# A change to a kernel

A Trainium2 kernel in raw Bass. Each change is traced through the code before it is run; then its result is given, and at the end why.

## The inputs

The reference program's inputs, by name, type and shape:

~~~text
L0_attn_a_x: float32 [4, 256, 512]
L0_attn_a_Wqkv: float32 [512, 384]
L0_attn_a_bqkv: float32 [384]
L0_attn_a_Wo: float32 [128, 512]
L0_attn_a_bo: float32 [512]
L0_attn_b_wq: float32 [512, 512]
L0_attn_b_wk: float32 [512, 512]
L0_attn_b_wv: float32 [512, 512]
L0_attn_b_wo: float32 [512, 512]
L0_ffn_qweight: int32 [512, 256]
L0_ffn_scale: float32 [512, 1]
L0_ffn_zero: float32 [512, 1]
L0_ffn_bias: float32 [512]
~~~

## The kernel

This version passes the check below. Parts that the changes do not touch are left out, as marked.

~~~python
from contextlib import ExitStack
import numpy as np
import concourse.bass as bass
from concourse import mybir
F32 = mybir.dt.float32
F32R = mybir.dt.float32r
BF16 = mybir.dt.bfloat16
I32 = mybir.dt.int32
ALU = mybir.AluOpType
ACT = mybir.ActivationFunctionType
AX = mybir.AxisListType.X
P = 128
B, S, C = 4, 256, 512
NT = S // P
KT = C // P
DA = C // 4
H, HD = 32, 16
THETA = 10000.0
EPS = 1e-5
UH = P // HD
NU = B * KT
GH = 4
NG = UH // GH
Q_PARTS = (0, 0, 0, 1, 1, 2)
K_PARTS = (0, 1, 2, 0, 1, 0)
KROWS = HD * len(Q_PARTS)
SROWS = KROWS + 2
QK_SLOTS = 4
V_SLOTS = 3
MASKED = -1.0e30
TWO_ONES = float(np.uint32(0x3F803F80).view(np.float32))
RSQRT_MAGIC = float(0x5F3759DF - (1 << 30) - (1 << 22))
NEWTON = 3
STAT_LINKS = 5 + 2 * NEWTON
STAT_SLOTS = 2
STAT_PARTS = (range(0, 3), range(3, 6), range(6, 9), range(9, STAT_LINKS))
BANKS = 8
BANK = 512
def rope_tables():
    inv = 1.0 / THETA ** (np.arange(0, HD, 2)[:HD // 2].astype(np.float32) / HD)
    f = np.outer(np.arange(S), inv).astype(np.float32)
    pair = (np.arange(P) % HD) // 2
    sign = np.where(np.arange(P) % 2 == 0, -1.0, 1.0).astype(np.float32)
    cos = np.cos(f).T[pair]
    sin = np.sin(f).T[pair] * sign[:, None]
    return np.ascontiguousarray(np.stack([cos, sin], 1).astype(np.float32))
PROLOGUE = [
# ... lines 48 to 53 left out
    ("ET", 1), ("WA", 0), ("LN", 2, 0, 0), ("LN", 2, 0, 1), ("LN", 2, 0, 2), ("SA", 2), ("OA", 1),
    ("WB", 1, 1), ("LN", 2, 0, 3), ("WA", 1), ("WB", 2, 0), ("SM", 2), ("LN", 2, 1, 0), ("T", 1, 3),
    ("NORM", 2, 0), ("T", 2, 0), ("LN", 2, 1, 1), ("LN", 2, 1, 2), ("LN", 2, 1, 3), ("WB", 2, 1), ("ET", 2),
    ("F", 2, 0, 1), ("NORM", 2, 1), ("F", 2, 0, 0), ("LN", 3, 0, 0), ("LN", 3, 0, 1), ("QKV", 3),
    ("LN", 3, 0, 2), ("T", 2, 1), ("OA", 2), ("SA", 3), ("LN", 3, 0, 3), ("F", 2, 1, 1), ("WA", 2),
    ("NORM", 3, 0), ("SM", 3), ("F", 2, 1, 0), ("ET", 3), ("T", 3, 0), ("OA", 3), ("WA", 3), ("WB", 3, 0),
    ("LN", 2, 2, 0), ("LN", 2, 2, 1), ("LN", 2, 2, 2), ("LN", 2, 2, 3), ("WB", 3, 1), ("PROJ", 0),
    ("NORM", 2, 2), ("LN", 2, 3, 0), ("T", 2, 2), ("LN", 2, 3, 1), ("LN", 2, 3, 2), ("LN", 2, 3, 3),
    ("P1", 0), ("PROJ", 1), ("P2", 0), ("F", 2, 2, 0), ("NORM", 2, 3), ("P3", 0), ("P1", 1), ("LN", 3, 1, 0),
    ("T", 2, 3), ("PROJ", 2), ("P2", 1), ("LN", 3, 1, 1), ("VP", 0), ("F", 2, 2, 1), ("P1", 2), ("P3", 1),
    ("LN", 3, 1, 2), ("PROJ", 3), ("LN", 3, 1, 3), ("S", 0, 0), ("P2", 2), ("P1", 3), ("NORM", 3, 1),
    ("F", 2, 3, 1), ("P3", 2), ("P2", 3), ("S", 0, 1), ("F", 2, 3, 0), ("VP", 1), ("S", 1, 0), ("MT", 0),
    ("T", 3, 1), ("P3", 3), ("S", 1, 1),
]
BODY = [
    ("LN", 2, 3, 0, 3), ("WO", -1, 0, 1), ("LN", -1, 4, 0, 2), ("P2", 3, None), ("T", 1, 3, 0),
    ("P3", 3, None), ("PROJ", 4, None), ("MT", 1, None), ("S", 2, 0, None), ("T", -1, 4, 3),
    ("ST", 0, 0, None), ("PV", -1, 1, None), ("VP", 4, 0), ("WO", -1, 1, 1), ("LN", 2, 3, 1, 3),
    ("LN", -1, 4, 1, 2), ("P1", 4, None), ("VP", 4, 2), ("LN", -1, 4, 2, 2), ("LN", 2, 3, 2, 3),
    ("F", -1, 4, 0, 3), ("NRM", -1, None), ("ST", 0, 1, None), ("LN", -1, 4, 3, 2), ("LN", 2, 3, 3, 3),
    ("NORM", -1, 4, 2), ("DT", -1, 0), ("NORM", 2, 3, 3), ("S", 2, 1, None), ("PV", 0, 0, None),
    ("F", -1, 4, 1, 3),
]
TAIL = [
# ... lines 78 to 85 left out
BODY_UNITS = 13
# ... lines 87 to 106 left out
JOBS = {"WT": 1, "T": 2, "QKV": 2, "SA": 1, "ET": 1, "OA": 1, "WA": NT, "F": 1, "PROJ": 1, "VP": 1, "MT": 1,
        "PV": 1, "NRM": 1, "DT": 2, "WO": 1, "KEEP": 1}
def xn_slot(s, b):
    return (b % 2, b % 2, 1, 0)[s - 1]
def hybrid_block_kernel(nc, x, Wqkv, bqkv, Wo, bo, wq, wk, wv, wo, qweight, scale, zero, bias, rope, out):
    steps = schedule()
    count, nth = {}, {}
    for st in steps:
        nth[st] = count.get(st[0], 0)
        count[st[0]] = nth[st] + 1
    bank_of, before, owner, turn, scores_on = {}, {}, [None] * BANKS, 0, False
    taken_by_scores = []
    for st in steps:
# ... lines 120 to 127 left out
    def job_count(job):
        if job[0] == "VA":
            return nth[("SA", job[1])] + 1
        return nth[job[:-1]] * JOBS[job[0]] + job[-1] + 1
    def last_linear(s, b):
        return max((("F", s, b, t, 0) for t in range(NT)), key=job_count)
    xt_slot, xt_before, xn_before, holder, xn_holder = {}, {}, {}, {}, {}
    for st in steps:
# ... lines 136 to 145 left out
    def last_reader(job):
        return ("PROJ", job[1] * 2 + 1, 0) if job and job[0] == "VP" else job
    with ExitStack() as ctx:
        def sb(name, shape, dt, where=ctx):
            return where.enter_context(nc.sbuf_tensor(name, shape, dt))
        def sem(name):
            return ctx.enter_context(nc.semaphore(name))
        psum = ctx.enter_context(nc.psum_tensor("psum", [P, BANKS * BANK], F32))
        def bank(k, n=1):
            return psum[:, k * BANK:(k + n) * BANK]
        X = sb("X", [P, B, NT, C], F32)
# ... lines 157 to 162 left out
        XN = sb("XN", [P, 3, NT, C], F32)
# ... lines 164 to 166 left out
        ident = sb("ident", [P, P], F32)
# ... lines 168 to 187 left out
        EA = sb("EA", [P, 2, NT, S], F32, early)
# ... lines 189 to 191 left out
        sum_a = sb("sum_a", [P, 2, NT], F32, early)
        inv_a = sb("inv_a", [P, 2, NT], F32, early)
        early.close()
        QS = sb("QS", [P, QK_SLOTS, UH, S], BF16)
        KS = sb("KS", [P, QK_SLOTS, UH, S], BF16)
        table = sb("table", [P, 2, S], F32)
        E = sb("E", [P, 2, GH * 3 * P], F32)
        OU = sb("OU", [P, NG, S], F32)
        V = sb("V", [P, V_SLOTS, NT, 2 * UH, 2 * HD], F32)
        parts = sb("parts", [P, 2, 3, 2 * S], BF16)
        SH = sb("SH", [P, 2, 2 * S], F32)
        CC = sb("CC", [P, 2, 2 * S], F32)
        nmax = sb("nmax", [P, 2, NT, UH], F32)
        mrow = sb("mrow", [UH, 2, 2, S], BF16)
        inv_o = sb("inv_o", [P, NG * NT * GH], F32)
        scratch = nc.dram_tensor("qk_parts", (2, 3, 2, P, S), BF16, kind="Internal").ap()
        made = {k: sem(f"made_{k}") for k in [*JOBS, "VA", "S", "ST"]}
        x_loaded = [sem(f"x_loaded{b}") for b in range(B)]
        wqkv_loaded, small_loaded, q_loaded = sem("wqkv_loaded"), sem("small_loaded"), sem("q_loaded")
        wo1_loaded, table_loaded = sem("wo1_loaded"), sem("table_loaded")
        staged = [sem(f"staged{m}") for m in range(4)]
        consts_ready, consts_cleared = sem("consts_ready"), sem("consts_cleared")
        ones_ready = sem("ones_ready")
# ... lines 215 to 218 left out
        xn_ready, bias_added = sem("xn_ready"), sem("bias_added")
        xh_ready, xl_ready = sem("xh_ready"), sem("xl_ready")
        qkv_ready, va_ready, nmax_a_ready = sem("qkv_ready"), sem("va_ready"), sem("nmax_a_ready")
        ea_ready, ea_normed, et_ready, oa_ready = sem("ea_ready"), sem("ea_normed"), sem("et_ready"), sem("oa_ready")
        resid_a, resid_f, resid_o = sem("resid_a"), sem("resid_f"), sem("resid_o")
        rope_parts, roped = sem("rope_parts"), sem("roped")
        part1_ready, rest1_ready, part2_ready, part3_ready = sem("part1"), sem("rest1"), sem("part2"), sem("part3")
        v_ready, max_ready, m1_ready, m2_ready = sem("v_ready"), sem("max_ready"), sem("m1_ready"), sem("m2_ready")
        exp_ready, masked, ou_ready, o_ready = sem("exp_ready"), sem("masked"), sem("ou_ready"), sem("o_ready")
        oh_ready, ol_ready = sem("oh_ready"), sem("ol_ready")
        parts_stored = [sem(f"parts_stored{i}") for i in range(2)]
        qk_loaded = [sem(f"qk_loaded{i}") for i in range(QK_SLOTS)]
        m_loaded = [sem(f"m_loaded{i}") for i in range(2)]
        out_done = sem("out_done")
# ... lines 233 to 237 left out
        def wait_job(eng, job):
            eng.wait_ge(made[job[0]], job_count(job))
        def projections_over(eng):
            eng.wait_ge(made["QKV"], 2 * B)
        def staging_over(eng):
            projections_over(eng)
            eng.wait_ge(wb_lo_ready, 2 * 4)
            eng.wait_ge(wf_ready, KT)
            eng.wait_ge(shift_ready, 1)
        def attention_over(eng):
            eng.wait_ge(resid_a, B * NT)
# ... lines 249 to 251 left out
        def rows(w):
            return w.rearrange("(k p) n -> p k n", p=P)
        def staging(m):
            return stage[:, m % 2, :].rearrange("p (k n) -> p k n", k=KT)
        block = ctx.enter_context(nc.Block())
        @block.sync
        def _(sp):
# ... lines 259 to 261 left out
            sp.dma_start(X[:, 1], x_v[1]).then_inc(x_loaded[1], 16)
            sp.dma_start(bqkv_c[:], bqkv_v, allow_slow_non_contiguous=True).then_inc(small_loaded, 16)
            sp.dma_start(scale_r[:], scale.rearrange("n a -> (n a)").partition_broadcast(P)).then_inc(small_loaded, 16)
            sp.dma_start(zero_r[:], zero.rearrange("n a -> (n a)").partition_broadcast(P)).then_inc(small_loaded, 16)
# ... lines 266 to 281 left out
            for st in steps:
                if st[0] == "P3":
                    u = st[1]
                    sp.wait_ge(part3_ready, u + 1)
                    if u >= 2:
                        sp.wait_ge(qk_loaded[(u - 2) % QK_SLOTS], 16 * 2 * len(Q_PARTS) * ((u - 2) // QK_SLOTS + 1))
                    sp.dma_start(scratch[u % 2].rearrange("c a d t -> d (c a) t"),
                                 parts[:, u % 2].rearrange("p c (a t) -> p (c a) t", a=2)
                                 ).then_inc(parts_stored[u % 2], 16)
                    sp.wait_ge(parts_stored[u % 2], 16 * (u // 2 + 1))
                    if u == 0:
                        staging_over(sp)
                    if u >= QK_SLOTS:
                        sp.wait_ge(made["ST"], nth[("ST", u - QK_SLOTS, NG - 1)] + 1)
                    for a, (stack, which) in enumerate(((QS, Q_PARTS), (KS, K_PARTS))):
                        for row, c in enumerate(which):
                            sp.dma_start(stack[row * HD:(row + 1) * HD, u % QK_SLOTS],
                                         scratch[u % 2, c, a].rearrange("(h d) t -> d h t", d=HD)
                                         ).then_inc(qk_loaded[u % QK_SLOTS], 16)
                if st[0] == "MT":
                    u = st[1]
                    sp.wait_ge(m2_ready, nth[st] + 1)
                    sp.wait_ge(m1_ready, nth[st] + 1)
                    for r in range(2):
                        sp.dma_start(QS[KROWS + r:KROWS + r + 1, u % QK_SLOTS], mrow[:, u % 2, r]
                                     ).then_inc(m_loaded[u % 2], 16)
                if st[0] == "F" and st[1] == 4:
                    b, t = st[2:]
                    sp.wait_ge(resid_f, nth[st] + 1)
# ... lines 311 to 313 left out
        def _(pool):
            links = [0]
            def link(ins):
                links[0] += 1
                ins.then_inc(pool_link, 1)
                pool.wait_ge(pool_link, links[0])
            nc.gpsimd.memset(ident[:], 0.0).then_inc(consts_cleared, 1)
            nc.gpsimd.memset(ident_h[:], 0.0).then_inc(consts_cleared, 1)
            nc.gpsimd.memset(tri[:], 0.0).then_inc(consts_cleared, 1)
            pool.wait_ge(consts_cleared, 3)
            for m in (ident, ident_h):
                nc.gpsimd.affine_select(out=m[:], in_=m[:], compare_op=ALU.not_equal, fill=1.0, base=0,
# ... lines 326 to 329 left out
            for st in steps:
                if st[0] in met and st[:2] != ("NORM", 3):
                    met[st[0]] += 1
                if st[0] == "NORM" and st[1] != 3:
                    s, b = st[1:]
                    pool.wait_ge(xn_ready, nth[st] + 1)
                    if s == 1 and b == 0:
                        pool.wait_ge(small_loaded, 16 * 5)
                    for t in range(NT):
                        nc.gpsimd.tensor_tensor(X[:, b, t], X[:, b, t], (bias_o if s == 1 else bias_f)[:], ALU.add
                                                ).then_inc(bias_added, 1)
                if st[0] == "WQ":
                    pool.wait_ge(wqkv_loaded, 16)
                    pool.wait_ge(wqkv_hi_ready, 1)
                    nc.gpsimd.tensor_tensor(wqkv_lo[:].rearrange("p k n -> p (k n)"), stage[:, 0, 0:KT * 3 * DA],
                                            wqkv_hi[:].bitcast(F32).rearrange("p k n -> p (k n)"), ALU.subtract
                                            ).then_inc(wqkv_lo_ready, 1)
                if st[0] == "WB":
                    m, part = st[1], slice(2 * st[2], 2 * st[2] + 2)
                    pool.wait_ge(staged[m], 16)
                    pool.wait_ge(wb_hi_ready, nth[st] + 1)
                    nc.gpsimd.tensor_tensor(wb_lo[:, m, part], staging(m)[:, part], wb_hi[:, m, part].bitcast(F32),
                                            ALU.subtract).then_inc(wb_lo_ready, 1)
                if st[0] == "PROJ":
                    u = st[1]
                    if u == 0:
                        pool.wait_ge(table_loaded, 16)
                    pool.wait_ge(rope_parts, u + 1)
                    sh = SH[:, u % 2].rearrange("p (a t) -> p a t", a=2)
                    link(nc.gpsimd.tensor_tensor(sh, sh, table[:, 1:2, :].to_broadcast((P, 2, S)), ALU.mult))
                    nc.gpsimd.tensor_tensor(SH[:, u % 2], SH[:, u % 2], CC[:, u % 2], ALU.add).then_inc(roped, 1)
                if st[0] == "VP" and st[1] == 0:
                    staging_over(pool)
                    attention_over(pool)
                    pool.wait_ge(bias_added, met["NORM"] * NT)
                    pool.wait_ge(wb_lo_ready, met["WB"])
                    if met["PROJ"]:
                        pool.wait_ge(roped, met["PROJ"])
                    if met["P1"]:
                        pool.wait_ge(rest1_ready, met["P1"])
                    nc.gpsimd.memset(KS[KROWS:P].bitcast(F32), TWO_ONES).then_inc(ones_ready, 1)
                    pool.wait_ge(ones_ready, 1)
                    nc.gpsimd.memset(V[:, :, :, :, HD:], 1.0).then_inc(ones_ready, 1)
                if st[0] == "P1":
                    u = st[1]
                    pool.wait_ge(roped, u + 1)
                    pool.wait_ge(part1_ready, u + 1)
                    nc.gpsimd.tensor_tensor(SH[:, u % 2], SH[:, u % 2], parts[:, u % 2, 0], ALU.subtract
                                            ).then_inc(rest1_ready, 1)
                if st[0] == "ST":
                    n = nth[st]
                    pool.wait_ge(exp_ready, n + 1)
                    for at, width in ((0, S), (GH * S, P)):
                        e = E[:, n % 2, at:at + GH * width].rearrange("p (h q) -> p h q", h=GH)[:, :, 0:P]
                        last = nc.gpsimd.affine_select(out=e, in_=e, compare_op=ALU.is_ge, fill=0.0, base=0,
                                                       pattern=[[0, GH], [1, P]], channel_multiplier=-1)
                    last.then_inc(masked, 1)
        @block.scalar
        def _(act):
            def copy(out_, in_):
                return nc.scalar.activation(out_, in_, ACT.Copy)
            for st in steps:
# ... lines 392 to 396 left out
                elif k == "WB":
                    m, part = st[1], slice(2 * st[2], 2 * st[2] + 2)
                    act.wait_ge(staged[m], 16)
                    copy(wb_hi[:, m, part], staging(m)[:, part]).then_inc(wb_hi_ready, 1)
                elif k == "WT":
                    wait_job(act, (*st, 0))
                    copy(wf[:, st[1]], bank(bank_of[(*st, 0)])).then_inc(wf_ready, 1)
                elif k == "NORM":
                    s, b = st[1:]
# ... lines 406 to 456 left out
                elif k == "ET":
                    b = st[1]
                    wait_job(act, (*st, 0))
                    if b >= 2:
                        wait_job(act, ("OA", b - 2, 0))
                    copy(ETs[:, b % 2].rearrange("p k q -> p (k q)"), bank(bank_of[(*st, 0)])).then_inc(et_ready, 1)
                elif k == "OA":
                    b = st[1]
                    wait_job(act, (*st, 0))
                    if b >= 2:
                        wait_job(act, ("WA", b - 2, NT - 1))
                    copy(OTa[:, b % 2], bank(bank_of[(*st, 0)])[:, 0:S]).then_inc(oa_ready, 1)
                elif k == "P1":
                    u = st[1]
                    act.wait_ge(roped, u + 1)
                    if u >= 2:
                        act.wait_ge(parts_stored[u % 2], 16 * (u // 2))
                    copy(parts[:, u % 2, 0], SH[:, u % 2]).then_inc(part1_ready, 1)
                elif k == "P2":
                    u = st[1]
                    act.wait_ge(rest1_ready, u + 1)
                    copy(parts[:, u % 2, 1], SH[:, u % 2]).then_inc(part2_ready, 1)
                elif k == "VP":
                    v = st[1]
                    wait_job(act, (*st, 0))
                    if v == 0:
                        act.wait_ge(ones_ready, 2)
                    if v >= V_SLOTS:
                        wait_job(act, ("PV", 2 * (v - V_SLOTS) + 1, NG - 1, 0))
                    copy(V[:, v % V_SLOTS, :, :, 0:HD],
                         bank(bank_of[(*st, 0)]).rearrange("p (t h d) -> p t h d", t=NT, d=HD)).then_inc(v_ready, 1)
                elif k == "MT":
                    u = st[1]
                    wait_job(act, (*st, 0))
                    if u >= 2:
                        act.wait_ge(m_loaded[u % 2], 32 * (u // 2))
                    copy(mrow[:, u % 2, 0], bank(bank_of[(*st, 0)])[0:UH, 0:S]).then_inc(m1_ready, 1)
                elif k == "ST":
                    n = nth[st]
# ... lines 496 to 502 left out
                elif k == "PV":
                    u, g = st[1:]
                    wait_job(act, (*st, 0))
                    if u:
                        wait_job(act, ("NRM", u - 1, 0))
                    copy(OU[:, g], bank(bank_of[(*st, 0)])[:, 0:S]).then_inc(ou_ready, 1)
                elif k == "DT":
                    b = st[1]
                    for j in range(2):
                        wait_job(act, (*st, j))
                        if j == 0:
                            wait_job(act, ("WO", b - 1, NT - 1, 0) if b else last_linear(2, B - 1))
                        copy(XT_hi[:, 1, 2 * j:2 * j + 2].rearrange("p k n -> p (k n)"), bank(bank_of[(*st, j)])
                             ).then_inc(oh_ready, 1)
        @block.vector
        def _(dve):
# ... lines 519 to 524 left out
            def link(ins):
                links[0] += 1
                ins.then_inc(dve_link, 1)
                dve.wait_ge(dve_link, links[0])
            def add_residual(job, b, t, sem_):
                wait_job(dve, job)
                nc.vector.tensor_tensor(X[:, b, t], X[:, b, t], bank(bank_of[job]), ALU.add).then_inc(sem_, 1)
            for st in steps:
                k = st[0]
                if k == "DQ":
# ... lines 535 to 539 left out
                    link(nc.vector.tensor_scalar(w[:, :, :, 1], q_int[:], 15, None, ALU.bitwise_and))
                    nc.vector.tensor_copy(staging(1), w_int).then_inc(unpacked, 1)
                    dve.wait_ge(small_loaded, 16 * 5)
                    nc.vector.scalar_tensor_tensor(shift_r[:], zero_r[:], -1.0, scale_r[:], ALU.mult, ALU.mult
# ... lines 544 to 588 left out
                elif k == "T":
                    slot = xt_slot[st]
                    for j in range(2):
# ... lines 592 to 594 left out
                        nc.vector.tensor_tensor(XT_lo[:, slot, 2 * j:2 * j + 2].rearrange("p k n -> p (k n)"),
                                                bank(bank_of[(*st, j)]),
                                                XT_hi[:, slot, 2 * j:2 * j + 2].bitcast(F32).rearrange("p k n -> p (k n)"),
                                                ALU.subtract).then_inc(xl_ready, 1)
                elif k == "SA":
                    b = st[1]
# ... lines 601 to 620 left out
                elif k == "F":
# ... lines 622 to 628 left out
                    dve.wait_ge(row_shifted, nth[st] + 1)
                    nc.vector.tensor_tensor(X[:, b, t], X[:, b, t], prod, ALU.add).then_inc(resid_f, 1)
                elif k == "DT":
                    b = st[1]
                    for j in range(2):
                        dve.wait_ge(oh_ready, b * 2 + j + 1)
                        if j == 0:
                            wait_job(dve, ("WO", b - 1, NT - 1, 0) if b else last_linear(2, B - 1))
                        nc.vector.tensor_tensor(XT_lo[:, 1, 2 * j:2 * j + 2].rearrange("p k n -> p (k n)"),
                                                bank(bank_of[(*st, j)]),
                                                XT_hi[:, 1, 2 * j:2 * j + 2].bitcast(F32).rearrange("p k n -> p (k n)"),
                                                ALU.subtract).then_inc(ol_ready, 1)
                elif k == "WO":
                    add_residual((*st, 0), st[1], st[2], resid_o)
                elif k == "PROJ":
                    u = st[1]
                    if u == 0:
                        dve.wait_ge(table_loaded, 16)
                    wait_job(dve, (*st, 0))
                    if u >= 2:
                        dve.wait_ge(part3_ready, u - 1)
                        dve.wait_ge(roped, u - 1)
                    ps = bank(bank_of[(*st, 0)])
                    nc.vector.stream_shuffle(SH[:, u % 2], ps, [i ^ 1 for i in range(32)])
                    nc.vector.tensor_tensor(CC[:, u % 2].rearrange("p (a t) -> p a t", a=2),
                                            ps.rearrange("p (a t) -> p a t", a=2),
                                            table[:, 0:1, :].to_broadcast((P, 2, S)), ALU.mult
                                            ).then_inc(rope_parts, 1)
                elif k == "P3":
                    u = st[1]
                    dve.wait_ge(part2_ready, u + 1)
                    nc.vector.tensor_tensor(parts[:, u % 2, 2], SH[:, u % 2], parts[:, u % 2, 1], ALU.subtract
                                            ).then_inc(part3_ready, 1)
                elif k == "S":
                    u, g = st[1:]
                    dve.wait_ge(made["S"], nth[st] + 1)
                    if g == 0 and u >= 2:
                        wait_job(dve, ("MT", u - 2, 0))
                    nc.vector.tensor_reduce(nmax[:, u % 2, 0, g * GH:(g + 1) * GH],
                                            bank(0).rearrange("p (h k) -> p h k", h=GH), AX, ALU.max, negate=True)
                    nc.vector.tensor_reduce(nmax[:, u % 2, 1, g * GH:(g + 1) * GH],
                                            bank(1, 2).rearrange("p (h k) -> p h k", h=GH), AX, ALU.max, negate=True
                                            ).then_inc(max_ready, 1)
                elif k == "MT":
                    u = st[1]
                    dve.wait_ge(m1_ready, nth[st] + 1)
                    nc.vector.tensor_tensor(mrow[:, u % 2, 1], bank(bank_of[(*st, 0)])[0:UH, 0:S], mrow[:, u % 2, 0],
                                            ALU.subtract).then_inc(m2_ready, 1)
                elif k == "NRM":
                    u = st[1]
# ... lines 679 to 692 left out
        def _(pe):
            def take(job):
                if before[job]:
                    pe.wait_ge(released[before[job][0]], job_count(before[job]))
                return bank(bank_of[job])
            def three_pass(out_, stat, mov, first, last):
                nc.tensor.matmul(out_, stat[0], mov[1], start=first, stop=False)
                nc.tensor.matmul(out_, stat[1], mov[0], start=False, stop=False)
                return nc.tensor.matmul(out_, stat[0], mov[0], start=False, stop=last)
            scores_on = False
            for st in steps:
# ... lines 704 to 722 left out
                elif k == "T":
                    s, b = st[1:]
                    slot = xn_slot(s, b)
                    if nth[st] == 0:
                        pe.wait_ge(consts_ready, 3)
                    pe.wait_ge(xn_ready, nth[("NORM", s, b)] + 1)
                    for j in range(2):
                        ps = take((*st, j))
# ... lines 731 to 833 left out
                elif k == "S":
                    u, g = st[1:]
                    slot = u % QK_SLOTS
                    pe.wait_ge(qk_loaded[slot], 16 * 2 * len(Q_PARTS) * (u // QK_SLOTS + 1))
                    if not scores_on:
                        scores_on = True
                        for job in taken_by_scores:
                            pe.wait_ge(released[job[0]], job_count(job))
                    if nth[st]:
                        pe.wait_ge(max_ready, nth[st])
                    nc.tensor.matmul(bank(0).rearrange("p (h k) -> p h k", h=GH), ident_h[:],
                                     tri[:].unsqueeze(1).to_broadcast((P, GH, P)),
                                     start=True, stop=False, skip_group_check=True)
                    for half in range(2):
                        nc.tensor.matmul(bank(1 + half).rearrange("p (h k) -> p h k", h=2)[:, :, P:S], ident_h[:],
                                         tri[:].unsqueeze(1).to_broadcast((P, 2, P)),
                                         start=True, stop=False, skip_group_check=True)
                    for j in range(GH):
                        h = g * GH + j
                        nc.tensor.matmul(bank(0)[:, j * P:(j + 1) * P], QS[0:KROWS, slot, h, 0:P],
                                         KS[0:KROWS, slot, h, 0:P], start=False, stop=True, skip_group_check=True)
                        last = nc.tensor.matmul(bank(1, 2)[:, j * S:(j + 1) * S], QS[0:KROWS, slot, h, P:S],
                                                KS[0:KROWS, slot, h, :], start=False, stop=True, skip_group_check=True)
                    last.then_inc(made[k], 1)
                elif k == "MT":
                    u = st[1]
                    pe.wait_ge(max_ready, nth[("S", u, NG - 1)] + 1)
                    ps = take((*st, 0))
                    for t in range(NT):
                        last = nc.tensor.transpose(ps[0:UH, t * P:(t + 1) * P], nmax[:, u % 2, t], ident[:])
                    last.then_inc(made[k], 1)
                elif k == "ST":
                    u, g = st[1:]
                    slot = u % QK_SLOTS
                    if g == 0:
                        pe.wait_ge(m_loaded[u % 2], 32 * (u // 2 + 1))
                    if u == 0 and g == 0:
                        pe.wait_ge(ones_ready, 2)
                    if nth[st]:
                        pe.wait_ge(exp_ready, nth[st])
                    for j in range(GH):
                        h = g * GH + j
                        nc.tensor.matmul(bank(3, 2)[:, j * S:(j + 1) * S], KS[0:SROWS, slot, h, 0:P],
                                         QS[0:SROWS, slot, h, :], start=True, stop=True)
                        last = nc.tensor.matmul(bank(5)[:, j * P:(j + 1) * P], KS[0:SROWS, slot, h, P:S],
                                                QS[0:SROWS, slot, h, P:S], start=True, stop=True)
                    last.then_inc(made[k], 1)
                elif k == "PV":
                    u, g = st[1:]
# ... lines 883 to 886 left out
                    for kt in range(NT):
                        for j in range(GH):
                            v = V[:, (u // 2) % V_SLOTS, kt, (u % 2) * UH + g * GH + j]
                            at = j * S if kt == 0 else GH * S + j * P
                            last = nc.tensor.matmul(ps[j * 32:(j + 1) * 32, kt * P:S], v,
                                                    E[:, n % 2, at:at + S - kt * P],
                                                    start=kt == 0, stop=kt == NT - 1, skip_group_check=True)
                    last.then_inc(made[k], 1)
                elif k == "NRM":
# ... lines 896 to 926 left out
_INS = ["L0_attn_a_x", "L0_attn_a_Wqkv", "L0_attn_a_bqkv", "L0_attn_a_Wo", "L0_attn_a_bo", "L0_attn_b_wq",
        "L0_attn_b_wk", "L0_attn_b_wv", "L0_attn_b_wo", "L0_ffn_qweight", "L0_ffn_scale", "L0_ffn_zero",
        "L0_ffn_bias"]
def kernel(**inputs):
    import concourse.bacc as bacc
    from concourse.bass_utils import run_bass_kernel_spmd
    nc = bacc.Bacc("TRN2", target_bir_lowering=False, num_devices=1)
    arrays = {n: np.ascontiguousarray(inputs[n]) for n in _INS}
    arrays["rope_table"] = rope_tables()
    args = [nc.dram_tensor(n, a.shape, mybir.dt.from_np(a.dtype), kind="ExternalInput").ap()
            for n, a in arrays.items()]
    out = nc.dram_tensor("out", (B, S, C), F32, kind="ExternalOutput").ap()
    hybrid_block_kernel(nc, *args, out)
    r = run_bass_kernel_spmd(nc, [arrays], core_ids=[0])
    return r.results[0]["out"]
~~~

## The check

Each version is built for the chip and then run in the instruction-level simulator with its race detector on. The run must end, and the outputs must be finite and agree with the reference within bounds. A version can fail by a data race, a semaphore race, a deadlock, NaN or inf, wrong values, a read of memory that it has not written, or a refusal by the build. The simulator fills memory that was never written with NaN and refuses most reads of bytes that still belong to an earlier tile.

## Change 1, to the kernel above

~~~diff
--- before.py
+++ after.py
@@ -21,19 +21,21 @@
 NU = B * KT
 GH = 4
 NG = UH // GH
-Q_PARTS = (0, 0, 0, 1, 1, 2)
-K_PARTS = (0, 1, 2, 0, 1, 0)
-KROWS = HD * len(Q_PARTS)
+HALF = 64
+HP = UH // 2
+KROWS = HD * 3
 SROWS = KROWS + 2
+QK_LOADS = 12
+M_LOADS = 4
 QK_SLOTS = 4
 V_SLOTS = 3
 MASKED = -1.0e30
-TWO_ONES = float(np.uint32(0x3F803F80).view(np.float32))
 RSQRT_MAGIC = float(0x5F3759DF - (1 << 30) - (1 << 22))
 NEWTON = 3
 STAT_LINKS = 5 + 2 * NEWTON
 STAT_SLOTS = 2
 STAT_PARTS = (range(0, 3), range(3, 6), range(6, 9), range(9, STAT_LINKS))
+PAIRED = ((0, 0, 1), (1, 0, 0), (1, 1, 0), (0, 1, 1), (1, 0, 1), (0, 0, 0), (1, 1, 1), (0, 1, 0))
 BANKS = 8
 BANK = 512
 def rope_tables():
@@ -57,16 +59,16 @@
     ("F", 2, 0, 1), ("NORM", 2, 1), ("F", 2, 0, 0), ("LN", 3, 0, 0), ("LN", 3, 0, 1), ("QKV", 3),
     ("LN", 3, 0, 2), ("T", 2, 1), ("OA", 2), ("SA", 3), ("LN", 3, 0, 3), ("F", 2, 1, 1), ("WA", 2),
     ("NORM", 3, 0), ("SM", 3), ("F", 2, 1, 0), ("ET", 3), ("T", 3, 0), ("OA", 3), ("WA", 3), ("WB", 3, 0),
-    ("LN", 2, 2, 0), ("LN", 2, 2, 1), ("LN", 2, 2, 2), ("LN", 2, 2, 3), ("WB", 3, 1), ("PROJ", 0),
+    ("LN", 2, 2, 0), ("LN", 2, 2, 1), ("LN", 2, 2, 2), ("LN", 2, 2, 3), ("WB", 3, 1), ("KO",), ("PROJ", 0),
     ("NORM", 2, 2), ("LN", 2, 3, 0), ("T", 2, 2), ("LN", 2, 3, 1), ("LN", 2, 3, 2), ("LN", 2, 3, 3),
-    ("P1", 0), ("PROJ", 1), ("P2", 0), ("F", 2, 2, 0), ("NORM", 2, 3), ("P3", 0), ("P1", 1), ("LN", 3, 1, 0),
-    ("T", 2, 3), ("PROJ", 2), ("P2", 1), ("LN", 3, 1, 1), ("VP", 0), ("F", 2, 2, 1), ("P1", 2), ("P3", 1),
-    ("LN", 3, 1, 2), ("PROJ", 3), ("LN", 3, 1, 3), ("S", 0, 0), ("P2", 2), ("P1", 3), ("NORM", 3, 1),
-    ("F", 2, 3, 1), ("P3", 2), ("P2", 3), ("S", 0, 1), ("F", 2, 3, 0), ("VP", 1), ("S", 1, 0), ("MT", 0),
+    ("P1", 0), ("PROJ", 1), ("F", 2, 2, 0), ("NORM", 2, 3), ("P3", 0), ("P1", 1), ("LN", 3, 1, 0),
+    ("T", 2, 3), ("PROJ", 2), ("LN", 3, 1, 1), ("VP", 0), ("F", 2, 2, 1), ("P1", 2), ("P3", 1),
+    ("LN", 3, 1, 2), ("PROJ", 3), ("LN", 3, 1, 3), ("S", 0, 0), ("P1", 3), ("NORM", 3, 1),
+    ("F", 2, 3, 1), ("P3", 2), ("S", 0, 1), ("F", 2, 3, 0), ("VP", 1), ("S", 1, 0), ("MT", 0),
     ("T", 3, 1), ("P3", 3), ("S", 1, 1),
 ]
 BODY = [
-    ("LN", 2, 3, 0, 3), ("WO", -1, 0, 1), ("LN", -1, 4, 0, 2), ("P2", 3, None), ("T", 1, 3, 0),
+    ("LN", 2, 3, 0, 3), ("WO", -1, 0, 1), ("LN", -1, 4, 0, 2), ("T", 1, 3, 0),
     ("P3", 3, None), ("PROJ", 4, None), ("MT", 1, None), ("S", 2, 0, None), ("T", -1, 4, 3),
     ("ST", 0, 0, None), ("PV", -1, 1, None), ("VP", 4, 0), ("WO", -1, 1, 1), ("LN", 2, 3, 1, 3),
     ("LN", -1, 4, 1, 2), ("P1", 4, None), ("VP", 4, 2), ("LN", -1, 4, 2, 2), ("LN", 2, 3, 2, 3),
@@ -192,19 +194,19 @@
         sum_a = sb("sum_a", [P, 2, NT], F32, early)
         inv_a = sb("inv_a", [P, 2, NT], F32, early)
         early.close()
-        QS = sb("QS", [P, QK_SLOTS, UH, S], BF16)
-        KS = sb("KS", [P, QK_SLOTS, UH, S], BF16)
+        QS = sb("QS", [P, QK_SLOTS, HP, S], F32R)
+        KS = sb("KS", [P, QK_SLOTS, HP, S], F32R)
         table = sb("table", [P, 2, S], F32)
         E = sb("E", [P, 2, GH * 3 * P], F32)
         OU = sb("OU", [P, NG, S], F32)
         V = sb("V", [P, V_SLOTS, NT, 2 * UH, 2 * HD], F32)
-        parts = sb("parts", [P, 2, 3, 2 * S], BF16)
+        parts = sb("parts", [P, 2, 2 * S], F32R)
         SH = sb("SH", [P, 2, 2 * S], F32)
         CC = sb("CC", [P, 2, 2 * S], F32)
-        nmax = sb("nmax", [P, 2, NT, UH], F32)
-        mrow = sb("mrow", [UH, 2, 2, S], BF16)
+        nmax = sb("nmax", [P, 2, NT, 2, HP], F32)
+        mrow = sb("mrow", [UH, 2, 2, S], F32R)
         inv_o = sb("inv_o", [P, NG * NT * GH], F32)
-        scratch = nc.dram_tensor("qk_parts", (2, 3, 2, P, S), BF16, kind="Internal").ap()
+        scratch = nc.dram_tensor("qk_parts", (2, 2, 2, P, S), F32, kind="Internal").ap()
         made = {k: sem(f"made_{k}") for k in [*JOBS, "VA", "S", "ST"]}
         x_loaded = [sem(f"x_loaded{b}") for b in range(B)]
         wqkv_loaded, small_loaded, q_loaded = sem("wqkv_loaded"), sem("small_loaded"), sem("q_loaded")
@@ -222,7 +224,7 @@
         ea_ready, ea_normed, et_ready, oa_ready = sem("ea_ready"), sem("ea_normed"), sem("et_ready"), sem("oa_ready")
         resid_a, resid_f, resid_o = sem("resid_a"), sem("resid_f"), sem("resid_o")
         rope_parts, roped = sem("rope_parts"), sem("roped")
-        part1_ready, rest1_ready, part2_ready, part3_ready = sem("part1"), sem("rest1"), sem("part2"), sem("part3")
+        part_hi_ready, part_lo_ready = sem("part_hi"), sem("part_lo")
         v_ready, max_ready, m1_ready, m2_ready = sem("v_ready"), sem("max_ready"), sem("m1_ready"), sem("m2_ready")
         exp_ready, masked, ou_ready, o_ready = sem("exp_ready"), sem("masked"), sem("ou_ready"), sem("o_ready")
         oh_ready, ol_ready = sem("oh_ready"), sem("ol_ready")
@@ -282,29 +284,38 @@
             for st in steps:
                 if st[0] == "P3":
                     u = st[1]
-                    sp.wait_ge(part3_ready, u + 1)
+                    sp.wait_ge(part_lo_ready, u + 1)
                     if u >= 2:
-                        sp.wait_ge(qk_loaded[(u - 2) % QK_SLOTS], 16 * 2 * len(Q_PARTS) * ((u - 2) // QK_SLOTS + 1))
-                    sp.dma_start(scratch[u % 2].rearrange("c a d t -> d (c a) t"),
-                                 parts[:, u % 2].rearrange("p c (a t) -> p (c a) t", a=2)
+                        sp.wait_ge(qk_loaded[(u - 2) % QK_SLOTS], 16 * QK_LOADS * ((u - 2) // QK_SLOTS + 1))
+                    sp.dma_start(scratch[u % 2, 0].rearrange("a d t -> d a t"),
+                                 parts[:, u % 2].bitcast(F32).rearrange("p (a t) -> p a t", a=2)
                                  ).then_inc(parts_stored[u % 2], 16)
-                    sp.wait_ge(parts_stored[u % 2], 16 * (u // 2 + 1))
+                    sp.dma_start(scratch[u % 2, 1].rearrange("a d t -> d a t"),
+                                 SH[:, u % 2].rearrange("p (a t) -> p a t", a=2)
+                                 ).then_inc(parts_stored[u % 2], 16)
+                    sp.wait_ge(parts_stored[u % 2], 32 * (u // 2 + 1))
                     if u == 0:
                         staging_over(sp)
+                        sp.wait_ge(ones_ready, 1)
                     if u >= QK_SLOTS:
                         sp.wait_ge(made["ST"], nth[("ST", u - QK_SLOTS, NG - 1)] + 1)
-                    for a, (stack, which) in enumerate(((QS, Q_PARTS), (KS, K_PARTS))):
-                        for row, c in enumerate(which):
-                            sp.dma_start(stack[row * HD:(row + 1) * HD, u % QK_SLOTS],
-                                         scratch[u % 2, c, a].rearrange("(h d) t -> d h t", d=HD)
-                                         ).then_inc(qk_loaded[u % QK_SLOTS], 16)
+                    for half in range(2):
+                        at = half * HALF
+                        for a, (stack, which) in enumerate(((QS, (0, 0, 1)), (KS, (0, 1, 0)))):
+                            for row, c in enumerate(which):
+                                sp.dma_start(stack[at + row * HD:at + (row + 1) * HD, u % QK_SLOTS].bitcast(F32),
+                                             scratch[u % 2, c, a].rearrange("(h f d) t -> f d h t", f=2, d=HD)[half]
+                                             ).then_inc(qk_loaded[u % QK_SLOTS], 16)
                 if st[0] == "MT":
                     u = st[1]
                     sp.wait_ge(m2_ready, nth[st] + 1)
                     sp.wait_ge(m1_ready, nth[st] + 1)
-                    for r in range(2):
-                        sp.dma_start(QS[KROWS + r:KROWS + r + 1, u % QK_SLOTS], mrow[:, u % 2, r]
-                                     ).then_inc(m_loaded[u % 2], 16)
+                    for half in range(2):
+                        for r in range(2):
+                            row = half * HALF + KROWS + r
+                            sp.dma_start(QS[row:row + 1, u % QK_SLOTS].bitcast(F32),
+                                         mrow[half * HP:(half + 1) * HP, u % 2, r].bitcast(F32)
+                                         ).then_inc(m_loaded[u % 2], 16)
                 if st[0] == "F" and st[1] == 4:
                     b, t = st[2:]
                     sp.wait_ge(resid_f, nth[st] + 1)
@@ -358,24 +369,25 @@
                     sh = SH[:, u % 2].rearrange("p (a t) -> p a t", a=2)
                     link(nc.gpsimd.tensor_tensor(sh, sh, table[:, 1:2, :].to_broadcast((P, 2, S)), ALU.mult))
                     nc.gpsimd.tensor_tensor(SH[:, u % 2], SH[:, u % 2], CC[:, u % 2], ALU.add).then_inc(roped, 1)
+                if st[0] == "KO":
+                    staging_over(pool)
+                    nc.gpsimd.memset(KS[:].bitcast(F32), 1.0).then_inc(ones_ready, 1)
                 if st[0] == "VP" and st[1] == 0:
-                    staging_over(pool)
                     attention_over(pool)
                     pool.wait_ge(bias_added, met["NORM"] * NT)
                     pool.wait_ge(wb_lo_ready, met["WB"])
                     if met["PROJ"]:
                         pool.wait_ge(roped, met["PROJ"])
                     if met["P1"]:
-                        pool.wait_ge(rest1_ready, met["P1"])
-                    nc.gpsimd.memset(KS[KROWS:P].bitcast(F32), TWO_ONES).then_inc(ones_ready, 1)
+                        pool.wait_ge(part_lo_ready, met["P1"])
                     pool.wait_ge(ones_ready, 1)
                     nc.gpsimd.memset(V[:, :, :, :, HD:], 1.0).then_inc(ones_ready, 1)
                 if st[0] == "P1":
                     u = st[1]
                     pool.wait_ge(roped, u + 1)
-                    pool.wait_ge(part1_ready, u + 1)
-                    nc.gpsimd.tensor_tensor(SH[:, u % 2], SH[:, u % 2], parts[:, u % 2, 0], ALU.subtract
-                                            ).then_inc(rest1_ready, 1)
+                    pool.wait_ge(part_hi_ready, u + 1)
+                    nc.gpsimd.tensor_tensor(SH[:, u % 2].bitcast(F32R), SH[:, u % 2], parts[:, u % 2].bitcast(F32), ALU.subtract
+                                            ).then_inc(part_lo_ready, 1)
                 if st[0] == "ST":
                     n = nth[st]
                     pool.wait_ge(exp_ready, n + 1)
@@ -470,12 +482,8 @@
                     u = st[1]
                     act.wait_ge(roped, u + 1)
                     if u >= 2:
-                        act.wait_ge(parts_stored[u % 2], 16 * (u // 2))
-                    copy(parts[:, u % 2, 0], SH[:, u % 2]).then_inc(part1_ready, 1)
-                elif k == "P2":
-                    u = st[1]
-                    act.wait_ge(rest1_ready, u + 1)
-                    copy(parts[:, u % 2, 1], SH[:, u % 2]).then_inc(part2_ready, 1)
+                        act.wait_ge(parts_stored[u % 2], 32 * (u // 2))
+                    copy(parts[:, u % 2], SH[:, u % 2]).then_inc(part_hi_ready, 1)
                 elif k == "VP":
                     v = st[1]
                     wait_job(act, (*st, 0))
@@ -489,7 +497,7 @@
                     u = st[1]
                     wait_job(act, (*st, 0))
                     if u >= 2:
-                        act.wait_ge(m_loaded[u % 2], 32 * (u // 2))
+                        act.wait_ge(m_loaded[u % 2], 16 * M_LOADS * (u // 2))
                     copy(mrow[:, u % 2, 0], bank(bank_of[(*st, 0)])[0:UH, 0:S]).then_inc(m1_ready, 1)
                 elif k == "ST":
                     n = nth[st]
@@ -646,7 +654,7 @@
                         dve.wait_ge(table_loaded, 16)
                     wait_job(dve, (*st, 0))
                     if u >= 2:
-                        dve.wait_ge(part3_ready, u - 1)
+                        dve.wait_ge(parts_stored[u % 2], 32 * (u // 2))
                         dve.wait_ge(roped, u - 1)
                     ps = bank(bank_of[(*st, 0)])
                     nc.vector.stream_shuffle(SH[:, u % 2], ps, [i ^ 1 for i in range(32)])
@@ -654,20 +662,15 @@
                                             ps.rearrange("p (a t) -> p a t", a=2),
                                             table[:, 0:1, :].to_broadcast((P, 2, S)), ALU.mult
                                             ).then_inc(rope_parts, 1)
-                elif k == "P3":
-                    u = st[1]
-                    dve.wait_ge(part2_ready, u + 1)
-                    nc.vector.tensor_tensor(parts[:, u % 2, 2], SH[:, u % 2], parts[:, u % 2, 1], ALU.subtract
-                                            ).then_inc(part3_ready, 1)
                 elif k == "S":
                     u, g = st[1:]
                     dve.wait_ge(made["S"], nth[st] + 1)
                     if g == 0 and u >= 2:
                         wait_job(dve, ("MT", u - 2, 0))
-                    nc.vector.tensor_reduce(nmax[:, u % 2, 0, g * GH:(g + 1) * GH],
-                                            bank(0).rearrange("p (h k) -> p h k", h=GH), AX, ALU.max, negate=True)
-                    nc.vector.tensor_reduce(nmax[:, u % 2, 1, g * GH:(g + 1) * GH],
-                                            bank(1, 2).rearrange("p (h k) -> p h k", h=GH), AX, ALU.max, negate=True
+                    nc.vector.tensor_reduce(nmax[:, u % 2, 0, :, 2 * g:2 * g + 2],
+                                            bank(0).rearrange("p (f h k) -> p f h k", f=2, k=P), AX, ALU.max, negate=True)
+                    nc.vector.tensor_reduce(nmax[:, u % 2, 1, :, 2 * g:2 * g + 2],
+                                            bank(1, 2).rearrange("p (f h k) -> p f h k", f=2, k=S), AX, ALU.max, negate=True
                                             ).then_inc(max_ready, 1)
                 elif k == "MT":
                     u = st[1]
@@ -834,7 +837,7 @@
                 elif k == "S":
                     u, g = st[1:]
                     slot = u % QK_SLOTS
-                    pe.wait_ge(qk_loaded[slot], 16 * 2 * len(Q_PARTS) * (u // QK_SLOTS + 1))
+                    pe.wait_ge(qk_loaded[slot], 16 * QK_LOADS * (u // QK_SLOTS + 1))
                     if not scores_on:
                         scores_on = True
                         for job in taken_by_scores:
@@ -848,35 +851,38 @@
                         nc.tensor.matmul(bank(1 + half).rearrange("p (h k) -> p h k", h=2)[:, :, P:S], ident_h[:],
                                          tri[:].unsqueeze(1).to_broadcast((P, 2, P)),
                                          start=True, stop=False, skip_group_check=True)
-                    for j in range(GH):
-                        h = g * GH + j
-                        nc.tensor.matmul(bank(0)[:, j * P:(j + 1) * P], QS[0:KROWS, slot, h, 0:P],
-                                         KS[0:KROWS, slot, h, 0:P], start=False, stop=True, skip_group_check=True)
-                        last = nc.tensor.matmul(bank(1, 2)[:, j * S:(j + 1) * S], QS[0:KROWS, slot, h, P:S],
-                                                KS[0:KROWS, slot, h, :], start=False, stop=True, skip_group_check=True)
+                    for half, i, t in PAIRED:
+                        rows_ = slice(half * HALF, half * HALF + KROWS)
+                        at = (bank(0)[:, (2 * half + i) * P:(2 * half + i + 1) * P] if t == 0 else
+                              bank(1 + half)[:, i * S:(i + 1) * S])
+                        last = nc.tensor.matmul(at, QS[rows_, slot, 2 * g + i, t * P:(t + 1) * P],
+                                                KS[rows_, slot, 2 * g + i, 0:(t + 1) * P], start=False, stop=True,
+                                                skip_group_check=True)
                     last.then_inc(made[k], 1)
                 elif k == "MT":
                     u = st[1]
                     pe.wait_ge(max_ready, nth[("S", u, NG - 1)] + 1)
                     ps = take((*st, 0))
                     for t in range(NT):
-                        last = nc.tensor.transpose(ps[0:UH, t * P:(t + 1) * P], nmax[:, u % 2, t], ident[:])
+                        last = nc.tensor.transpose(ps[0:UH, t * P:(t + 1) * P],
+                                                   nmax[:, u % 2, t].rearrange("p f h -> p (f h)"), ident[:])
                     last.then_inc(made[k], 1)
                 elif k == "ST":
                     u, g = st[1:]
                     slot = u % QK_SLOTS
                     if g == 0:
-                        pe.wait_ge(m_loaded[u % 2], 32 * (u // 2 + 1))
+                        pe.wait_ge(m_loaded[u % 2], 16 * M_LOADS * (u // 2 + 1))
                     if u == 0 and g == 0:
                         pe.wait_ge(ones_ready, 2)
                     if nth[st]:
                         pe.wait_ge(exp_ready, nth[st])
-                    for j in range(GH):
-                        h = g * GH + j
-                        nc.tensor.matmul(bank(3, 2)[:, j * S:(j + 1) * S], KS[0:SROWS, slot, h, 0:P],
-                                         QS[0:SROWS, slot, h, :], start=True, stop=True)
-                        last = nc.tensor.matmul(bank(5)[:, j * P:(j + 1) * P], KS[0:SROWS, slot, h, P:S],
-                                                QS[0:SROWS, slot, h, P:S], start=True, stop=True)
+                    for half, i, t in PAIRED:
+                        rows_ = slice(half * HALF, half * HALF + SROWS)
+                        kt = 1 - t
+                        at = (bank(5)[:, (2 * half + i) * P:(2 * half + i + 1) * P] if kt else
+                              bank(3 + half)[:, i * S:(i + 1) * S])
+                        last = nc.tensor.matmul(at, KS[rows_, slot, 2 * g + i, kt * P:(kt + 1) * P],
+                                                QS[rows_, slot, 2 * g + i, kt * P:S], start=True, stop=True)
                     last.then_inc(made[k], 1)
                 elif k == "PV":
                     u, g = st[1:]
@@ -887,7 +893,8 @@
                     for kt in range(NT):
                         for j in range(GH):
                             v = V[:, (u // 2) % V_SLOTS, kt, (u % 2) * UH + g * GH + j]
-                            at = j * S if kt == 0 else GH * S + j * P
+                            fi = 2 * (j % 2) + j // 2
+                            at = fi * S if kt == 0 else GH * S + fi * P
                             last = nc.tensor.matmul(ps[j * 32:(j + 1) * 32, kt * P:S], v,
                                                     E[:, n % 2, at:at + S - kt * P],
                                                     start=kt == 0, stop=kt == NT - 1, skip_group_check=True)
~~~

### Trace

1. The diff, hunk by hunk.
- Constants: `KROWS` = 48, `SROWS` = 50, `HALF` = 64, `HP` = 4, `QK_LOADS` = 12, `M_LOADS` = 4, a `PAIRED` order; `TWO_ONES` goes.
- PROLOGUE and BODY: `("KO",)` added before `("PROJ", 0)`; every `P2` removed.
- Buffers: QS and KS become F32R `[P,4,4,256]`; `parts` loses its part axis; `nmax` and `scratch` are reshaped, and `mrow` becomes F32R.
- Semaphores: part_hi_ready and part_lo_ready replace four.
- sync: two stores per unit, twelve F32 loads, four mask-row loads.
- pool: KO memset of all KS; VP wait renamed; P1 writes the low part over SH.
- scalar: P1 writes high parts; P2 gone; MT count.
- vector: PROJ waits on parts_stored; P3 gone; S reductions by half.
- tensor: S, MT, ST and PV reindexed, with banks 0-5.

2. Space. QS was 4·8·256·2 = 16384 bytes and is 4·4·256·4 = 16384; KS likewise. `parts` goes 6144 → 4096 and `mrow` 2048 → 4096; `nmax` is equal. The total is unchanged. SH, CC and `nmax` move down 2048 bytes, SH into room that `parts` held. Whether an early tile reaches there depends on omitted allocation lines.

3. Which head sits where? The load `"(h f d) t -> f d h t"` with f=2, d=16 puts head 2h+f in half f, index h. S uses index 2g+i, so the head is 4g+2i+half, j = 2i+half. PV needs column block 2·half+i; `fi = 2 * (j % 2) + j // 2` gives j=0,1,2,3 → 0,2,1,3. ST writes `bank(3 + half)[:, i*S...]` and `bank(5)[:, (2*half+i)*P...]`, the same order. Closed.

4. Do maxima reach the right heads? Bank 0 splits as f=2, h=2, k=128; banks 1-2 as f=2, h=2, k=256. The output `nmax[..., :, 2*g:2*g+2]` has shape [P,2,2]. After the transpose, row f·4+h holds half f, index h. The loads take `mrow[half*HP:(half+1)*HP]`, 4×256 elements, into QS rows 48, 49, 112, 113, viewed as [1,4,256]. KO's ones fill those KS rows. Sizes match.

5. Products. Q parts (0,0,1) against K parts (0,1,0) give hi·hi, hi·lo and lo·hi. Rows 48 and 49 add the mask's high and low parts times 1.0. Only lo·lo is dropped, which is small, as in `three_pass`.

6. Do row tiles collide? The Trainium skill's PSUM page says that writes from different row tiles must not meet in one bank. S banks in `PAIRED` order are 1, 0, 0, 1, 2, 0, 2, 0, with halves 0,1,1,0,1,0,1,0. The overlap to fear is half 1's `(1,1,0)` against half 0's `(0,0,0)`, both in bank 0. Between them stand `(0,1,1)` on half 0 and `(1,0,1)` on half 1. Matmuls start and complete in program order per the TensorE page, and `(1,0,1)` needs the same rows as `(1,1,0)`, so bank 0's earlier write has streamed first. In streamed columns, half 0 runs 256, 256, 128, 128 and half 1 runs 128, 128, 256, 256: bank 0 belongs to half 1 in the first 256 and to half 0 from 512. ST mirrors this with banks 3, 5, 5, 3, 4, 5, 4, 5. The 128-row mask matmuls share rows with both halves.

7. Accumulation. Mask matmuls with start=True clear whole banks 0, 1, 2 before any product. In banks 1 and 2 columns 0:P of each head have clear bits, so start=False overwrites there and adds in P:S. ST's start=True clears bits only, and every ST product is a complete one.

8. Hi and lo. Scalar P1 waits `roped >= u+1`, reads SH, increments part_hi_ready; pool waits for it before overwriting SH, then increments part_lo_ready. Sync waits part_lo_ready, which implies both parts. PROJ u=2 rewrites `SH[:, 0]` after `parts_stored[0] >= 32`; the two stores of u=0 give exactly 32. u=3 waits 32 on the other semaphore; u=15 waits 224 = 32·7, met by units 1,3,…,13. A partial store cannot make up a full 32, because u+2 is issued only after u's total.

9. Could PROJ's new wait deadlock? PROJ 2 needs the store of P3 0, issued before sync's `staging_over` and `ones_ready` waits. PROJ 3 needs P3 1, listed earlier; sync reaches it once KO, also earlier, is done. In BODY, PROJ u+4 needs P3 u+2, in the preceding trip or in PROLOGUE. The waits point back in the schedule, so no cycle shows.

10. Counts. qk_loaded: 2·2·3 = 12 loads, 192 per unit, as before. m_loaded: 64 per unit; scalar at u=2 waits 64 and ST at u=0 waits 64. Unit u+2's DMA cannot start before scalar saw u complete. QS slot reuse at u=4 waits for ST of unit 0, and MT's DMA follows on sync.

11. KO's region. KO waits `staging_over`, then writes all four KS slots; the first loads wait `ones_ready >= 1`, and V's memset supplies the second increment. Could an attention tile still live in KS bytes? The old memset sat behind `attention_over` too, though old loads named only staging_over. `wb_lo_ready >= 8` follows scalar's WB 3,1, which is behind its ET 3 and OA 3 waits, so the early EA readers are done. WA 3's operands are not covered by that; their placement is in omitted lines. This remains unverified.

12. Operand legality. KS and QS slices start at partitions 0 and 64, with 48 or 50 rows. GpSimd touches SBUF only. DMA sides are both F32, with no cast. MT's `mrow[:, u % 2, 0]` is now F32R read without the `.bitcast(F32)` other subtractions carry. The Trainium skill says only that DMA reads a float32r source as float32; it does not settle a VectorE read. The bytes are 4-byte floats, so values are sound, but a builder objection is not excluded.

13. Schedule. P2 at offset 3 over 13 units covered 3 to 15, so TAIL owes none. KO is outside JOBS, so it makes no bank request on the printed lines; schedule() itself is omitted.

14. Forecast: the version should pass. The riskiest new access is the store of low parts from SH against the next stream_shuffle, closed by `dve.wait_ge(parts_stored[u % 2], 32 * (u // 2))`. Remaining doubts are KO's aliasing, a data race if real, and the unbitcast mrow read.

Verdict before the run: it passes the check (chance of passing: 77 in 100).

### Result

The version failed with a data race.

~~~text
PsumBankConflict: PSUM bank conflict (core 0): PE WRITE(psum) and the earlier PE WRITE(psum) both use PSUM bank 0, partitions 0-31, and nothing orders them: the earlier instruction is PE instruction #474 and engine PE is only synchronized with PE instructions through #468. PSUM collision: two Tensor Engine matmuls from different row tiles (stationary operands at SBUF partitions 64 and 0, tiling mode 64x128) write the same PSUM bank quadrant (partitions 0-127 and 0-127) without ordering. The PE array runs different row tiles of one tiling mode concurrently; on trn2 this is NRT error 1004 (PSUM_COLLISION) at 4 or more fp32 columns per matmul and silently wrong sums at 1-2 columns.
Prior Instruction I-2993 :  PE Matmult out=[dt.float32@psum_set+384:[[4096, 128], [1, 128]]] in=[dt.float32r@KS_set+262400:[[4096, 48], [1, 128]], dt.float32r@QS_set+262400:[[4096, 48], [1, 128]]] start_tensor_calc=False stop_tensor_calc=True tile_size=(64, 128) tile_position=(64, 0) 
Current Instruction I-2996 :  PE Matmult out=[dt.float32@psum_set:[[4096, 128], [1, 128]]] in=[dt.float32r@KS_set:[[4096, 48], [1, 128]], dt.float32r@QS_set:[[4096, 48], [1, 128]]] start_tensor_calc=False stop_tensor_calc=True tile_size=(64, 128) tile_position=(0, 0) 
~~~

## Trying a fix

In `S`, unit 0 or a multiple of four, group 0, `PAIRED` entry `(1, 1, 0)` is the message's earlier matmul, PE #474: rows from 64, bank 0, column (2·1+1)·128 = 384. Three entries later `(0, 0, 0)` writes column 0 of that bank from row 0. Disjoint columns still share bank and quadrants. PE is synchronized only through #468. Step 6 took queue order and streamed lengths for ordering, but different row tiles run concurrently. The change's half-and-`PAIRED` split set this off; full-order rows had no second row tile. `ST` repeats it in bank 5. A repair can make half 0 wait for half 1's completed writes. Separate banks would need four per stage, where each has three. A semaphore on `(1, 1, 0)`, awaited before `(0, 0, 0)`, covers both half-1 writes and leaves the rest paired.

~~~diff
--- before.py
+++ after.py
@@ -226,4 +226,5 @@
         rope_parts, roped = sem("rope_parts"), sem("roped")
         part_hi_ready, part_lo_ready = sem("part_hi"), sem("part_lo")
+        half_turned = sem("half_turned")
         v_ready, max_ready, m1_ready, m2_ready = sem("v_ready"), sem("max_ready"), sem("m1_ready"), sem("m2_ready")
         exp_ready, masked, ou_ready, o_ready = sem("exp_ready"), sem("masked"), sem("ou_ready"), sem("o_ready")
@@ -704,4 +705,5 @@
                 return nc.tensor.matmul(out_, stat[0], mov[0], start=False, stop=last)
             scores_on = False
+            turns = 0
             for st in steps:
                 k = st[0]
@@ -853,4 +855,6 @@
                                          start=True, stop=False, skip_group_check=True)
                     for half, i, t in PAIRED:
+                        if (half, i, t) == (0, 0, 0):
+                            pe.wait_ge(half_turned, turns)
                         rows_ = slice(half * HALF, half * HALF + KROWS)
                         at = (bank(0)[:, (2 * half + i) * P:(2 * half + i + 1) * P] if t == 0 else
@@ -859,4 +863,7 @@
                                                 KS[rows_, slot, 2 * g + i, 0:(t + 1) * P], start=False, stop=True,
                                                 skip_group_check=True)
+                        if (half, i, t) == (1, 1, 0):
+                            turns += 1
+                            last.then_inc(half_turned, 1)
                     last.then_inc(made[k], 1)
                 elif k == "MT":
@@ -878,4 +885,6 @@
                         pe.wait_ge(exp_ready, nth[st])
                     for half, i, t in PAIRED:
+                        if (half, i, t) == (0, 0, 0):
+                            pe.wait_ge(half_turned, turns)
                         rows_ = slice(half * HALF, half * HALF + SROWS)
                         kt = 1 - t
@@ -884,4 +893,7 @@
                         last = nc.tensor.matmul(at, KS[rows_, slot, 2 * g + i, kt * P:(kt + 1) * P],
                                                 QS[rows_, slot, 2 * g + i, kt * P:S], start=True, stop=True)
+                        if (half, i, t) == (1, 1, 0):
+                            turns += 1
+                            last.then_inc(half_turned, 1)
                     last.then_inc(made[k], 1)
                 elif k == "PV":
~~~

Each group raises `half_turned` once and waits for the running count before half 0 enters bank 0 or 5, so the two row tiles are ordered there. Matmuls complete in order, so `(1, 0, 0)` is covered too. The increment precedes its wait in one queue, which excludes a deadlock. One semaphore is added where the change dropped two. Later stages, first `MT` and `ST`, may still hide a fault: values and the unbitcast `mrow` read are untested. Chance of passing: 82 in 100.

The patched version passed the check.

The run confirms that a completion increment on `(1, 1, 0)`, awaited before `(0, 0, 0)`, orders the halves; the patched version was not run on a chip. The patch cures the fault. In each group it gives up any overlap of `(1, 1, 0)` with `(0, 0, 0)` and the entries queued behind it. The bank 5 hunk was never run alone; its need is read from the code, where before the patch the two halves write bank 5 in the same order with no wait between them.

## Why change 1 failed

The rule is on the Trainium skill's PSUM page: different row tiles may not write one bank and quadrant at the same time, and software must synchronize them. Before the change, the S and ST products took 96 or 98 rows from partition 0, so neither loop had a second row tile. For a chip, a real overlap at 128 columns would be error 1004; whether streaming times would keep the pair apart was not run.

The trace in hindsight. Step 6 found the right pair and closed it wrongly. That `(1,0,1)` needs the rows of `(1,1,0)` bears on when columns enter the array; it does not show that the writes of `(1,1,0)` are over when `(0,0,0)`, which uses other rows and waited on nothing of half 1, begins to write. The counts of 256 and 512 streamed columns estimate timing; they are not an ordering.

Program order of starts and completions does not stop matmuls of different row tiles from overlapping. The TensorE page shows starts about 4 ns apart. "ST mirrors this" carried the same error to bank 5.

The doubts in steps 11 and 12, KO's region and the unbitcast `mrow` read, lie in lines that the repair does not alter, and the patched version passed. Step 14 ranked the SH store as riskiest and omitted the row tiles. Step 1 speaks of mask-row loads and step 5 calls rows 48 and 49 the mask's, but these rows hold the high and low parts of the negated row maxima; that slip does not bear on this failure.

To carry over. When matmuls of one tiling mode are split over row tiles that share a PSUM bank and quadrant, look for a completion wait or an explicit drain between the last write of one tile and the first of the other. Instruction order and streamed-column counts are not that ordering.
